# A change to a kernel

A Trainium2 kernel in Tile for eight cores. Each change is traced through the code before it is run; then its result is given, and at the end why.

## The inputs

From the reference program:

~~~python
kernel_name = 'mk_prb_d1_jaxref_r4_309c20'
def setup_float32(seed: int=0):
    np.random.seed(seed)
    _w = jnp.asarray
    def _L0_attn_setup():
        import jax, jax.numpy as jnp
        import numpy as np
        B, T, C = (8, 256, 512)
        def wkv(time_decay, time_first, k, v):
            w = -jnp.exp(time_decay)
            u = time_first
            b, t, c = k.shape
            k_t = jnp.transpose(k, (1, 0, 2))
            v_t = jnp.transpose(v, (1, 0, 2))
            def step(carry, kv):
                p, q, o = carry
                kt, vt = kv
                no = jnp.maximum(o, u + kt)
                A = jnp.exp(o - no)
                Bc = jnp.exp(u + kt - no)
                y = (A * p + Bc * vt) / (A * q + Bc)
                no2 = jnp.maximum(w + o, kt)
                A2 = jnp.exp(w + o - no2)
                B2 = jnp.exp(kt - no2)
                return ((A2 * p + B2 * vt, A2 * q + B2, no2), y)
            init = (jnp.zeros((b, c), k.dtype), jnp.zeros((b, c), k.dtype), jnp.full((b, c), -1e+38, k.dtype))
            _, y = jax.lax.scan(step, init, (k_t, v_t))
            return jnp.transpose(y, (1, 0, 2))
        key = jax.random.key(0)
        k1, k2, k3, k4, k5 = jax.random.split(key, 5)
        x = jax.random.normal(k1, (B, T, C), dtype=jnp.float32)
        W_rvk = jax.random.normal(k2, (3 * C, C), dtype=jnp.float32) / np.sqrt(C).astype(np.float32)
        W_out = jax.random.normal(k3, (C, C), dtype=jnp.float32) / np.sqrt(C).astype(np.float32)
        time_decay = jax.random.normal(k4, (C,), dtype=jnp.float32) * 0.1
        time_first = jax.random.normal(k5, (C,), dtype=jnp.float32) * 0.1
        return {'x': x, 'W_rvk': W_rvk, 'W_out': W_out, 'time_decay': time_decay, 'time_first': time_first}
    _L0_attn_in = _L0_attn_setup()
    def _L0_ffn_setup():
        import jax, jax.numpy as jnp
        import numpy as np
        B, S, H = (2, 512, 512)
        INTER = 256
        N_ROUTED = 8
        ZERO = 4
        TOTAL = N_ROUTED + ZERO
        TOP_K = 2
        SCALE = 1.5
        key = jax.random.key(0)
        k0, k1, k2, k3, k4, k5 = jax.random.split(key, 6)
        w = 0.02
        return {'hidden_states': jax.random.normal(k0, (B, S, H), jnp.float32), 'classifier_w': jax.random.normal(k1, (TOTAL, H), jnp.float32) * w, 'e_score_correction_bias': jax.random.normal(k2, (TOTAL,), jnp.float32) * w, 'gate_w': jax.random.normal(k3, (N_ROUTED, INTER, H), jnp.float32) * w, 'up_w': jax.random.normal(k4, (N_ROUTED, INTER, H), jnp.float32) * w, 'down_w': jax.random.normal(k5, (N_ROUTED, H, INTER), jnp.float32) * w}
    _L0_ffn_in = _L0_ffn_setup()
    _d = {'L0_attn_x': _L0_attn_in['x'], 'L0_attn_W_rvk': _L0_attn_in['W_rvk'], 'L0_attn_W_out': _L0_attn_in['W_out'], 'L0_attn_time_decay': _L0_attn_in['time_decay'], 'L0_attn_time_first': _L0_attn_in['time_first'], 'L0_ffn_classifier_w': _L0_ffn_in['classifier_w'], 'L0_ffn_e_score_correction_bias': _L0_ffn_in['e_score_correction_bias'], 'L0_ffn_gate_w': _L0_ffn_in['gate_w'], 'L0_ffn_up_w': _L0_ffn_in['up_w'], 'L0_ffn_down_w': _L0_ffn_in['down_w']}
    _x0 = _d['L0_attn_x']
    _d['L0_attn_x'] = jax.random.normal(jax.random.fold_in(jax.random.key(0), 1), (1, 2048, 512), dtype=_x0.dtype)
    del _x0
    return _d
def setup_inputs():
    return {k: jnp.asarray(v).astype(jnp.bfloat16) for k, v in setup_float32(0).items()}
~~~

## The kernel

This version passes the check below.

~~~python
from concourse import mybir
import concourse.bass as bass
from concourse.kernels.custom_comms.operand import get_peer_info
from concourse.libnrt import PhysicalAddress
from concourse.masks import make_identity
from concourse.replica_groups import logical_to_physical_core_id
AX = ("core_a", "core_b", "hbm")
ACT = mybir.ActivationFunctionType
ALU = mybir.AluOpType
ENG = mybir.EngineType
X = mybir.AxisListType.X
BF = mybir.dt.bfloat16
F32 = mybir.dt.float32
NEG = -1e38
T = 256
NE = 8
def input_shard_spec():
    return {"L0_attn_x": (None, AX, None)}
def kernel(tc, ins, outs):
    nc = tc.nc
    with (
        tc.sbuf_pool(name="c", bufs=1) as cp,
        tc.sbuf_pool(name="wk", bufs=3) as wk,
        tc.psum_pool(name="po", bufs=1) as po,
        tc.psum_pool(name="pg", bufs=2) as pg,
        tc.psum_pool(name="pm", bufs=2) as pm,
    ):
        with tc.manual_schedule(engines={ENG.PE, ENG.Activation, ENG.DVE, ENG.Pool}):
            body(tc, nc, ins, outs, cp, wk, po, pg, pm)
def body(tc, nc, ins, outs, cp, wk, po, pg, pm):
    V, S, G, PE = nc.vector, nc.scalar, nc.gpsimd, nc.tensor
    out = outs[0]
    x = ins["L0_attn_x"]
    w_rvk, w_out = ins["L0_attn_W_rvk"], ins["L0_attn_W_out"]
    gw, uw, dw = ins["L0_ffn_gate_w"], ins["L0_ffn_up_w"], ins["L0_ffn_down_w"]
    cw, eb = ins["L0_ffn_classifier_w"], ins["L0_ffn_e_score_correction_bias"]
    td, tf = ins["L0_attn_time_decay"], ins["L0_attn_time_first"]
    xr = x[0].rearrange("(a p) d -> p a d", p=128)
    xs = [cp.tile([128, 512], BF, name=f"xs{a}") for a in range(2)]
    small = cp.tile([12, 512], BF, name="small")
    tdr = cp.tile([4, 128], BF, name="tdr")
    tfr = cp.tile([4, 128], BF, name="tfr")
    ebb = cp.tile([128, 12], BF, name="ebb")
    nc.sync.dma_start(out=xs[0][:], in_=xr[:, 0, :])
    nc.sync.dma_start(out=xs[1][:], in_=xr[:, 1, :])
    G.dma_start(out=tdr[:], in_=td[:].rearrange("(a p) -> a p", p=128))
    S.preload_act_table(ACT.Exp)
    wvk = cp.tile([128, 4, 1024], BF, name="wvk")
    wr = cp.tile([128, 4, 512], BF, name="wr")
    wpr = [(wr, 0), (wvk, 0), (wvk, 512)]
    wo = cp.tile([128, 4, 512], BF, name="wo")
    nc.sync.dma_start_transpose(wvk[:, :, 512:1024], w_rvk[1024:1536, :])
    nc.sync.dma_start_transpose(wvk[:, :, 0:512], w_rvk[512:1024, :])
    nc.sync.dma_start_transpose(wr[:], w_rvk[0:512, :])
    gt = [cp.tile([128, 4, 512], BF, name=f"gt{e}") for e in range(NE // 2)]
    ut = [cp.tile([128, 4, 512], BF, name=f"ut{e}") for e in range(NE // 2)]
    d01 = cp.tile([128, 2, 2048], BF, name="d01")
    d23 = [cp.tile([128, 2, 1024], BF, name=f"d{e}") for e in (2, 3)]
    def load_g(e):
        nc.sync.dma_start_transpose(gt[e][:], gw[2 * e : 2 * e + 2].rearrange("e i h -> (e i) h"))
    def load_u(e):
        nc.sync.dma_start_transpose(ut[e][:], uw[2 * e : 2 * e + 2].rearrange("e i h -> (e i) h"))
    def load_d(t, e0, e1):
        nc.sync.dma_start_transpose(t[:], dw[e0:e1].rearrange("e h i -> (e h) i"))
    def dcols(e, j, c0, c1):
        t, e0 = (d01, 0) if e < 4 else (d23[e // 2 - 2], e // 2 * 2)
        return t[:, j, (e - e0) * 512 + c0 : (e - e0) * 512 + c1]
    load_g(0)
    load_u(0)
    gn = cp.tile([128, 4, 512], BF, name="gn")
    nc.sync.dma_start(out=gn[:], in_=gw[2:4].rearrange("e (a p) h -> p (e a) h", p=128))
    ident = cp.tile([128, 128], BF, name="ident")
    junk = cp.tile([128, 512], BF, name="junk")
    V.memset(junk[:], 1.0)
    make_identity(nc, ident[:])
    mhalf = cp.tile([128, 2], F32, name="mhalf")
    G.memset(mhalf[:], -0.5)
    revt = cp.tile([128, T], F32, name="revt")
    G.iota(revt[:], pattern=[[-1, T]], base=T - 1, channel_multiplier=0, allow_small_or_imprecise_dtypes=True)
    fwdt = cp.tile([128, T], F32, name="fwdt")
    G.iota(fwdt[:], pattern=[[1, T]], base=1, channel_multiplier=0, allow_small_or_imprecise_dtypes=True)
    G.dma_start(out=tfr[:], in_=tf[:].rearrange("(a p) -> a p", p=128))
    G.dma_start(out=small[:], in_=cw[:, :])
    G.dma_start(out=ebb[:], in_=eb[:].unsqueeze(0).to_broadcast([128, 12]))
    iota12 = cp.tile([128, 12], F32, name="iota12")
    G.iota(iota12[:], pattern=[[1, 12]], base=0, channel_multiplier=0, allow_small_or_imprecise_dtypes=True)
    tab = cp.tile([128, 3, 16], F32, name="tab")
    mytab = cp.tile([128, 3, 8], F32, name="mytab")
    wd = cp.tile([128, 4, 8], F32, name="wd")
    nloc = cp.tile([128, 4, T + 1], F32, name="nloc")
    G.memset(nloc[:, :, 0], NEG)
    G.memset(tab[:], 0.0)
    G.iota(tab[:, 0, 0:7], pattern=[[-T, 7]], base=6 * T, channel_multiplier=0, allow_small_or_imprecise_dtypes=True)
    G.memset(tab[:, 1, 0:7], 1.0)
    G.memset(tab[:, 2, 7:16], NEG)
    def warm(n):
        for i in range(n):
            pj = pm.tile([128, 512], F32, name="pt")
            PE.matmul(pj[:], junk[:, 0:128], junk[:], start=True, stop=True)
    warm(4)
    st = cp.tile([128, 2, 6], F32, name="st")
    mv = [cp.tile([128, 2], F32, name=f"mv{a}") for a in range(2)]
    var = cp.tile([128, 2], F32, name="var")
    rstd = cp.tile([128, 2], F32, name="rstd")
    xn = [cp.tile([128, 512], BF, name=f"xn{a}") for a in range(2)]
    tdt = cp.tile([128, 4], F32, name="tdt")
    cwt = cp.tile([128, 4, 12], BF, name="cwt")
    pt = pm.tile([128, 4, 256], BF, name="pt")
    PE.transpose(pt[:, 0, 0:4], tdr[:], ident[0:4, 0:4])
    warm(7)
    wdec = cp.tile([128, 4], F32, name="wdec")
    nwdec = cp.tile([128, 4], F32, name="nwdec")
    hu = cp.tile([128, 4], F32, name="hu")
    dk = cp.tile([128, 4, T], F32, name="dk")
    dkf = cp.tile([128, 4, T], F32, name="dkf")
    S.activation(nwdec[:], pt[:, 0, 0:4], ACT.Exp)
    S.mul(wdec[:], nwdec[:], -1.0)
    for c in range(4):
        S.activation(dk[:, c, :], revt[:], ACT.Copy, scale=wdec[:, c : c + 1])
    for c in range(2):
        S.activation(dkf[:, c, :], fwdt[:], ACT.Copy, scale=wdec[:, c : c + 1])
    for a in range(2):
        V.bn_stats(out=st[:, a, :], in_=xs[a][:])
    for a in range(2):
        V.bn_aggr(out=mv[a][:], in_=st[:, a, :])
    for a in range(2):
        V.tensor_scalar_add(var[:, a : a + 1], mv[a][:, 1:2], 1e-5)
    G.tensor_tensor(out=rstd[:], in0=var[:], in1=mhalf[:], op=ALU.pow)
    for a in range(2):
        V.tensor_scalar(out=xn[a][:], in0=xs[a][:], scalar1=mv[a][:, 0:1], scalar2=rstd[:, a : a + 1], op0=ALU.subtract, op1=ALU.mult)
    pid = G.partition_id()
    G.tensor_copy(mytab[:], tab[:, :, bass.ds(7 - pid, 8)])
    xnt = cp.tile([128, 4, T], BF, name="xnt")
    pts = [pm.tile([128, 4, 256], BF, name="pt") for _ in range(2)]
    for a in range(2):
        for c in range(4):
            PE.transpose(pts[c // 2][:, c % 2, a * 128 : (a + 1) * 128], xn[a][:, c * 128 : (c + 1) * 128], ident[:])
    V.tensor_copy(xnt[:, 0:2, :], pts[0][:, 0:2, :])
    S.copy(xnt[:, 2:4, :], pts[1][:, 0:2, :])
    for c in range(2, 4):
        S.activation(dkf[:, c, :], fwdt[:], ACT.Copy, scale=wdec[:, c : c + 1])
    for c in range(4):
        V.scalar_tensor_tensor(out=wd[:, c, :], in0=mytab[:, 0, :], scalar=wdec[:, c : c + 1], in1=mytab[:, 2, :], op0=ALU.mult, op1=ALU.add)
    ksb = cp.tile([128, 4, T], F32, name="ksb")
    vsb = cp.tile([128, 4, T], BF, name="vsb")
    thr = cp.tile([128, 4, T], BF, name="thr")
    def proj(i, h):
        ps = pg.tile([128, 2, T], F32, name="gu"[h])
        for j in range(2):
            w, d0 = wpr[i]
            d0 += (2 * h + j) * 128
            for c in range(4):
                PE.matmul(ps[:, j, :], w[:, c, d0 : d0 + 128], xnt[:, c, :], start=(c == 0), stop=(c == 3))
        return ps
    summ = cp.tile([128, 3, 4], F32, name="summ")
    nego = cp.tile([128, 4], F32, name="nego")
    kd = cp.tile([128, 4, T], F32, name="kd")
    ke = cp.tile([128, 4, T], F32, name="ke")
    scr = cp.tile([128, T], F32, name="scr")
    mc = cp.tile([128, 4, T], F32, name="mc")
    mx = cp.tile([128, 2], F32, name="mx")
    pr = cp.tile([128, 2, 12], F32, name="pr")
    sm = cp.tile([128, 2], F32, name="sm")
    bi = cp.tile([128, 2, 12], F32, name="bi")
    m8 = cp.tile([128, 2, 8], F32, name="m8")
    i8 = cp.tile([128, 2, 8], mybir.dt.uint32, name="i8")
    i8f = cp.tile([128, 2, 8], F32, name="i8f")
    wt = cp.tile([128, 2, 12], F32, name="wt")
    wt2 = cp.tile([128, 2, 12], F32, name="wt2")
    wtb = cp.tile([128, 2, 8], BF, name="wtb")
    wz = cp.tile([128, 2], F32, name="wz")
    mloc = cp.tile([128, 4, T], F32, name="mloc")
    def nscan(c):
        V.tensor_tensor_scan(out=nloc[:, c, 1:], data0=ksb[:, c, :], data1=wdec[:, c : c + 1].to_broadcast([128, T]), initial=NEG, op0=ALU.max, op1=ALU.add)
    for h in range(2):
        hs = slice(2 * h, 2 * h + 2)
        ps = proj(2, h)
        S.copy(ksb[:, hs, :], ps[:])
        G.tensor_tensor(out=mc[:, hs, :], in0=dkf[:, hs, :], in1=ksb[:, hs, :], op=ALU.subtract)
        for c in (2 * h, 2 * h + 1):
            V.tensor_tensor_reduce(out=kd[:, c, :], in0=ksb[:, c, :], in1=dk[:, c, :], scale=1.0, scalar=NEG, op0=ALU.add, op1=ALU.max, accum_out=summ[:, 0, c : c + 1])
        V.tensor_scalar_mul(nego[:, hs], summ[:, 0, hs], -1.0)
    def chunk_q(c):
        S.activation(ke[:, c, :], kd[:, c, :], ACT.Exp, bias=nego[:, c : c + 1], accum_out=summ[:, 1, c : c + 1])
    def chunk_p(h, ps):
        S.copy(vsb[:, 2 * h : 2 * h + 2, :], ps[:])
        for c in (2 * h, 2 * h + 1):
            V.tensor_tensor_reduce(out=scr[:], in0=ke[:, c, :], in1=vsb[:, c, :], scale=1.0, scalar=0.0, op0=ALU.mult, op1=ALU.add, accum_out=summ[:, 2, c : c + 1])
    pt = pm.tile([128, 4, 256], BF, name="pt")
    for c in range(4):
        PE.transpose(pt[:, c, 0:12], small[0:12, c * 128 : (c + 1) * 128], ident[0:12, 0:12])
    PE.transpose(pt[:, 0, 16:20], tfr[:], ident[0:4, 0:4])
    V.tensor_copy(tdt[:], pt[:, 0, 16:20])
    V.tensor_copy(cwt[:], pt[:, :, 0:12])
    G.tensor_tensor(out=hu[:], in0=nwdec[:], in1=tdt[:], op=ALU.subtract)
    G.tensor_scalar_mul(hu[:], hu[:], 0.5)
    chunk_q(0)
    chunk_q(1)
    nscan(0)
    chunk_p(0, proj(1, 0))
    chunk_q(2)
    chunk_q(3)
    vps = proj(1, 1)
    lg = pm.tile([128, 4, 128], F32, name="pt")
    for a in range(2):
        for c in range(4):
            PE.matmul(lg[:, a, 0:12], xnt[:, c, a * 128 : (a + 1) * 128], cwt[:, c, :], start=(c == 0), stop=(c == 3))
    nscan(1)
    V.tensor_reduce(out=mx[:], in_=lg[:, 0:2, 0:12], axis=X, op=ALU.max, negate=True)
    chunk_p(1, vps)
    for a in range(2):
        S.activation(pr[:, a, :], lg[:, a, 0:12], ACT.Exp, bias=mx[:, a : a + 1], accum_out=sm[:, a : a + 1])
    allsum = cp.tile([128, 8, 12], F32, name="allsum")
    with tc.collective(replica_groups=[list(range(8))], shared_outs=[allsum[:]], sems=1) as cc:
        (recv,) = cc.sems
        cc.remote_dma_broadcast_einops(allsum[:], summ[:].rearrange("p a b -> p (a b)"), remote_sem=recv, repeat="R p f -> S p R f")
        cc.wait_inc(recv, 16, acquire=[allsum[:]])
    load_u(1)
    load_d(d01, 0, 4)
    for e in (2, 3):
        load_g(e)
        load_u(e)
        if e == 3:
            nc.sync.dma_start_transpose(wo[:], w_out[:, :])
        load_d(d23[e - 2], 2 * e, 2 * e + 2)
    for h in range(2):
        ps = proj(0, h)
        S.activation(thr[:, 2 * h : 2 * h + 2, :], ps[:], ACT.Tanh, scale=0.5)
    for c in range(2, 4):
        nscan(c)
    for h in range(2):
        hs = slice(2 * h, 2 * h + 2)
        G.tensor_tensor(out=mloc[:, hs, :], in0=nloc[:, hs, 0:T], in1=ksb[:, hs, :], op=ALU.subtract)
    G.tensor_scalar(out=thr[:], in0=thr[:], scalar1=0.5, scalar2=0.5, op0=ALU.mult, op1=ALU.add)
    def route_a():
        V.reciprocal(sm[:], sm[:])
        for a in range(2):
            V.tensor_scalar_mul(pr[:, a, :], pr[:, a, :], sm[:, a : a + 1])
        V.tensor_add(bi[:], pr[:], ebb[:].unsqueeze(1).to_broadcast([128, 2, 12]))
        for a in range(2):
            V.max(out=m8[:, a, :], in_=bi[:, a, :])
        V.tensor_scalar_mul(pr[:], pr[:], 1.5)
        for a in range(2):
            V.max_index(out=i8[:, a, :], in_max=m8[:, a, :], in_values=bi[:, a, :])
    def route_b():
        for a in range(2):
            V.scalar_tensor_tensor(out=wt[:, a, :], in0=iota12[:], scalar=i8f[:, a, 0:1], in1=pr[:, a, :], op0=ALU.is_equal, op1=ALU.mult)
            V.scalar_tensor_tensor(out=wt2[:, a, :], in0=iota12[:], scalar=i8f[:, a, 1:2], in1=pr[:, a, :], op0=ALU.is_equal, op1=ALU.mult)
        V.tensor_add(wt[:], wt[:], wt2[:])
    dg = cp.tile([128, 2, 128], BF, name="dg")
    def route_c():
        V.tensor_copy(wtb[:], wt[:, :, 0:8])
        V.tensor_reduce(out=wz[:], in_=wt[:, :, 8:12], axis=X, op=ALU.add)
        for a in range(2):
            V.tensor_scalar_mul(dg[:, a, :], ident[:], wz[:, a : a + 1])
    wbc = cp.tile([128, NE, T], BF, name="wbc")
    def bcast(e2):
        pb = pm.tile([128, 2, T], F32, name="pt")
        for j in range(2):
            for a in range(2):
                PE.matmul(pb[:, j, a * 128 : (a + 1) * 128], wtb[:, a, 2 * e2 + j : 2 * e2 + j + 1].to_broadcast([128, 128]), ident[:], start=True, stop=True)
        return e2, pb
    def bcast_out(e2, pb):
        S.copy(wbc[:, 2 * e2 : 2 * e2 + 2, :], pb[:])
    acc = [po.tile([128, 512], F32, name=f"acc{a}") for a in range(2)]
    def half_up(e, w, tag, t0, n):
        ps = pg.tile([128, 2, T], F32, name=tag)
        for j in range(2):
            i0 = (e % 2) * 256 + j * 128
            for c in range(4):
                PE.matmul(ps[:, j, 0:n], w[:, c, i0 : i0 + 128], xnt[:, c, t0 : t0 + n], start=(c == 0), stop=(c == 3))
        return ps
    def gate(e, t0=0, n=T):
        return half_up(e, gt[e // 2], "g", t0, n)
    def up(e, t0=0, n=T):
        return half_up(e, ut[e // 2], "u", t0, n)
    def gate_up(e, t0=0, n=T):
        return e, gate(e, t0, n), up(e, t0, n), t0, n
    def act_silu(e, pgt, put, t0, n, last=None):
        s = wk.tile([128, 2, T], BF, name="s")
        h = wk.tile([128, 2, T], BF, name="h")
        S.activation(s[:, :, 0:n], pgt[:, :, 0:n], ACT.Silu)
        V.tensor_mul(h[:, :, 0:n], put[:, :, 0:n], s[:, :, 0:n])
        return weigh(e, h, t0, n, last)
    def weigh(e, h, t0, n, last=None):
        ac = wk.tile([128, 2, T], BF, name="ac", bufs=9)
        (last or G).tensor_tensor(out=ac[:, :, 0:n], in0=h[:, :, 0:n], in1=wbc[:, e, t0 : t0 + n].unsqueeze(1).to_broadcast([128, 2, n]), op=ALU.mult)
        return e, ac, t0, n
    def tanh_act(e, pgt, put, t0, n):
        th = wk.tile([128, 2, T], BF, name="th")
        ub = wk.tile([128, 2, T], BF, name="ub")
        S.activation(th[:], pgt[:], ACT.Tanh, scale=0.5)
        S.activation(ub[:], put[:], ACT.Copy, scale=0.5)
        return e, pgt, th, ub
    def tanh_mul(e, pgt, th, ub):
        h = wk.tile([128, 2, T], BF, name="h")
        V.scalar_tensor_tensor(out=h[:], in0=th[:], scalar=1.0, in1=pgt[:], op0=ALU.add, op1=ALU.mult)
        V.tensor_mul(h[:], h[:], ub[:])
        return e, h, 0, T
    banks = [(acc[0], 0, 0, 512), (acc[1], 1, 0, 256)]
    def residual(b):
        ps, a, c0, c1 = banks[b]
        PE.matmul(ps[:, 0 : c1 - c0], ident[:], xs[a][:, c0:c1], start=True, stop=False)
    def residual_z(b):
        ps, a, c0, c1 = banks[b]
        PE.matmul(ps[:, 0 : c1 - c0], dg[:, a, :], xn[a][:, c0:c1], start=False, stop=False)
    def down(e, ac, t0, n, b, stop=False):
        ps, a, c0, c1 = banks[b]
        o = a * 128 - t0
        for j in range(2):
            PE.matmul(ps[:, 0 : c1 - c0], ac[:, j, o : o + 128], dcols(e, j, c0, c1), start=False, stop=stop and j == 1)
    def down2(x):
        for b in range(len(banks)):
            down(*x, b)
    def wout(b):
        ps, a, c0, c1 = banks[b]
        for c in range(4):
            PE.matmul(ps[:, 0 : c1 - c0], yt[:, c, a * 128 : (a + 1) * 128], wo[:, c, c0:c1], start=False, stop=False)
    asv = allsum[:].rearrange("p r (a c) -> p a c r", a=3)
    oc = cp.tile([128, 4, 8], F32, name="oc")
    O = cp.tile([128, 4], F32, name="O")
    ec = cp.tile([128, 4, 8], F32, name="ec")
    qc = cp.tile([128, 4, 8], F32, name="qc")
    qc2 = cp.tile([128, 4, 8], F32, name="qc2")
    P0 = cp.tile([128, 4], F32, name="P0")
    Q0 = cp.tile([128, 4], F32, name="Q0")
    pfull = cp.tile([128, 4, T + 1], BF, name="pfull")
    qfull = cp.tile([128, 4, T + 1], BF, name="qfull")
    m = cp.tile([128, 4, T], F32, name="m")
    a2 = cp.tile([128, 4, T], BF, name="a2")
    b2 = cp.tile([128, 4, T], BF, name="b2")
    bv = cp.tile([128, 4, T], BF, name="bv")
    sg = cp.tile([128, 4, T], BF, name="sg")
    t1 = cp.tile([128, 4, T], BF, name="t1")
    t2 = cp.tile([128, 4, T], F32, name="t2")
    rec = cp.tile([128, 4, T], BF, name="rec")
    t3 = cp.tile([128, 4, T], BF, name="t3")
    r1 = cp.tile([128, 4, T], F32, name="r1")
    r2 = cp.tile([128, 4, T], F32, name="r2")
    yt = cp.tile([128, 4, T], BF, name="yt")
    def decays_m(h):
        for c in (2 * h, 2 * h + 1):
            V.scalar_tensor_tensor(out=m[:, c, :], in0=mc[:, c, :], scalar=O[:, c : c + 1], in1=mloc[:, c, :], op0=ALU.add, op1=ALU.max)
    def decays(h):
        hs = slice(2 * h, 2 * h + 2)
        S.activation(r1[:, hs, :], m[:, hs, :], ACT.Relu)
        S.activation(b2[:, hs, :], r1[:, hs, :], ACT.Exp, scale=-1.0)
        S.activation(r2[:, hs, :], m[:, hs, :], ACT.Relu, scale=-1.0)
        S.activation(a2[:, hs, :], r2[:, hs, :], ACT.Exp, scale=-1.0)
        G.tensor_tensor(out=bv[:, hs, :], in0=b2[:, hs, :], in1=vsb[:, hs, :], op=ALU.mult)
    def bonus(c):
        S.activation(sg[:, c, :], m[:, c, :], ACT.Tanh, bias=hu[:, c : c + 1], scale=0.5)
    def scan_q(c):
        V.tensor_tensor_scan(out=qfull[:, c, 1:], data0=a2[:, c, :], data1=b2[:, c, :], initial=Q0[:, c : c + 1], op0=ALU.mult, op1=ALU.add)
    def scan_p(c):
        V.tensor_tensor_scan(out=pfull[:, c, 1:], data0=a2[:, c, :], data1=bv[:, c, :], initial=P0[:, c : c + 1], op0=ALU.mult, op1=ALU.add)
        G.tensor_tensor(out=t1[:, c, :], in0=pfull[:, c, 0:T], in1=vsb[:, c, :], op=ALU.subtract)
    def mix_den():
        V.tensor_scalar(out=sg[:], in0=sg[:], scalar1=0.5, scalar2=0.5, op0=ALU.mult, op1=ALU.add)
        V.scalar_tensor_tensor(out=t2[:], in0=qfull[:, :, 0:T], scalar=-1.0, in1=sg[:], op0=ALU.add, op1=ALU.mult)
    def mix_num(h):
        hs = slice(2 * h, 2 * h + 2)
        V.tensor_mul(t1[:, hs, :], t1[:, hs, :], sg[:, hs, :])
        V.tensor_add(t1[:, hs, :], t1[:, hs, :], vsb[:, hs, :])
        V.tensor_mul(t3[:, hs, :], t1[:, hs, :], thr[:, hs, :])
    g0 = gate_up(0)
    pw = [pm.tile([128, 2, 512], BF, name="pt") for _ in range(2)]
    for c in range(4):
        for a in range(4):
            PE.transpose(pw[c // 2][:, c % 2, a * 128 : (a + 1) * 128], gn[:, a, c * 128 : (c + 1) * 128], ident[:])
    g1 = gate_up(1)
    for a in range(2):
        residual(a)
    x0 = tanh_act(*g0)
    for h in range(2):
        S.copy(gt[1][:, 2 * h : 2 * h + 2, :], pw[h][:])
    route_a()
    V.tensor_add(oc[:], asv[:, 0], wd[:])
    V.tensor_copy(i8f[:], i8[:])
    V.tensor_reduce(out=O[:], in_=oc[:], axis=X, op=ALU.max)
    V.tensor_sub(oc[:], oc[:], O[:].unsqueeze(2).to_broadcast([128, 4, 8]))
    decays_m(0)
    S.activation(r1[:, 0:2, :], m[:, 0:2, :], ACT.Relu)
    S.activation(b2[:, 0:2, :], r1[:, 0:2, :], ACT.Exp, scale=-1.0)
    G.tensor_tensor(out=bv[:, 0:2, :], in0=b2[:, 0:2, :], in1=vsb[:, 0:2, :], op=ALU.mult)
    S.activation(ec[:], oc[:], ACT.Exp)
    x1 = tanh_act(*g1)
    S.activation(r2[:, 0:2, :], m[:, 0:2, :], ACT.Relu, scale=-1.0)
    S.activation(a2[:, 0:2, :], r2[:, 0:2, :], ACT.Exp, scale=-1.0)
    h0 = tanh_mul(*x0)
    route_b()
    route_c()
    h1 = tanh_mul(*x1)
    g2 = gate_up(2)
    b0 = bcast(0)
    b1 = bcast(1)
    bcast_out(*b0)
    a0 = weigh(*h0)
    bcast_out(*b1)
    a1 = weigh(*h1)
    x2 = tanh_act(*g2)
    decays_m(1)
    V.tensor_mul(ec[:], ec[:], mytab[:, 1, :].unsqueeze(1).to_broadcast([128, 4, 8]))
    V.tensor_mul(qc[:], ec[:], asv[:, 1])
    V.tensor_mul(qc2[:], ec[:], asv[:, 2])
    V.tensor_reduce(out=Q0[:], in_=qc[:], axis=X, op=ALU.add)
    V.tensor_reduce(out=P0[:], in_=qc2[:], axis=X, op=ALU.add)
    V.tensor_copy(qfull[:, :, 0], Q0[:])
    V.tensor_copy(pfull[:, :, 0], P0[:])
    decays(1)
    scan_q(0)
    scan_q(1)
    h2 = tanh_mul(*x2)
    a2_ = weigh(*h2)
    for a in range(2):
        residual_z(a)
    g3 = gate_up(3)
    scan_p(0)
    scan_p(1)
    x3 = tanh_act(*g3)
    for c in range(4):
        bonus(c)
    scan_q(2)
    scan_q(3)
    h3 = tanh_mul(*x3)
    a3_ = weigh(*h3)
    mix_den()
    scan_p(2)
    scan_p(3)
    down2(a0)
    down2(a1)
    b2_ = bcast(2)
    b3_ = bcast(3)
    bcast_out(*b2_)
    bcast_out(*b3_)
    g4 = gate_up(4)
    x4 = tanh_act(*g4)
    S.preload_act_table_set("natural_log_exp_and_others")
    h4 = tanh_mul(*x4)
    a4_ = weigh(*h4)
    mix_num(0)
    S.activation(t2[:], t2[:], ACT.Ln, bias=1.0)
    S.activation(rec[:], t2[:], ACT.Exp, scale=-1.0)
    S.preload_act_table(ACT.Silu)
    mix_num(1)
    down2(a2_)
    g5 = gate_up(5)
    down2(a3_)
    V.tensor_mul(yt[:], t3[:], rec[:])
    a5_ = act_silu(*g5, last=V)
    of = [[cp.tile([128, 256], BF, name=f"of{a}{i}") for i in range(2)] for a in range(2)]
    g60 = gate_up(6, 0, 128)
    a60 = act_silu(*g60, last=V)
    down2(a4_)
    banks.append((pm.tile([128, 512], F32, name="pt"), 1, 256, 512))
    residual(2)
    residual_z(2)
    for x in (a0, a1, a2_):
        down(*x, 2)
    wout(0)
    g70 = gate_up(7, 0, 128)
    a70 = act_silu(*g70, last=V)
    down(*a5_, 0)
    down(*a60, 0)
    down(*a70, 0, stop=True)
    S.copy(of[0][0][:], acc[0][:, 0:256])
    V.tensor_copy(of[0][1][:], acc[0][:, 256:512])
    g61 = gate_up(6, 128, 128)
    a61 = act_silu(*g61, last=V)
    g71 = gate_up(7, 128, 128)
    a71 = act_silu(*g71, last=V)
    down(*a5_, 1)
    wout(1)
    down(*a61, 1)
    down(*a71, 1, stop=True)
    S.copy(of[1][0][:], banks[1][0][:, 0:256])
    for x in (a3_, a4_, a5_):
        down(*x, 2)
    wout(2)
    down(*a61, 2)
    down(*a71, 2, stop=True)
    S.copy(of[1][1][:], banks[2][0][:, 0:256])
    pieces = ((0, 0), (0, 1), (1, 0), (1, 1))
    groups = ((1, 4), (4, 8))
    every = [[cp.tile([128, r1 - r0, 256], BF, name=f"every{i}{r0}") for r0, r1 in groups] for i in range(len(pieces))]
    outv = out[0].rearrange("(r a p) d -> a p r d", r=8, a=2)
    with tc.collective(replica_groups=[list(range(8))], shared_outs=[t[:] for ts in every for t in ts], sems=2 * len(pieces)) as cc:
        for arm in tc.SwitchCoreId([ENG.Pool, ENG.SP], n=128):
            rank = arm.logical % 8
            base = arm.logical - rank
            def place(r):
                return PhysicalAddress.from_phys(logical_to_physical_core_id(base + r, arm.node_id_4))
            to = get_peer_info(arm.pa, place(0))
            if rank == 0:
                cc.wait_entry_barrier(synchronizes=[t[:] for ts in every for t in ts])
            for i, (a, h) in enumerate(pieces):
                cols = slice(h * 256, h * 256 + 256)
                if rank == 0:
                    nc.sync.dma_start(out=outv[a, :, 0, cols], in_=of[a][h][:])
                for k, (r0, r1) in enumerate(groups):
                    sem = cc.sems[2 * i + k]
                    if rank == 0:
                        total = sum(bin(get_peer_info(place(r), place(0)).peer_dma_mask).count("1") for r in range(r0, r1))
                        cc.wait_inc(sem, total, acquire=[every[i][k][:]])
                        nc.sync.dma_start(out=outv[a, :, r0:r1, cols], in_=every[i][k][:])
                    elif r0 <= rank < r1:
                        cc.remote_dma(
                            every[i][k][:, rank - r0, :],
                            of[a][h][:],
                            remote_sem=sem,
                            pid=to.peer_pid,
                            routing_id=to.peer_routing_id,
                            dma_engine_mask=to.peer_dma_mask,
                        )
~~~

## The check

Each version is built for the chip and then run in the instruction-level simulator with its race detector on. The run must end, and the outputs must be finite and agree with the reference within bounds. A version can fail by a data race, a semaphore race, a deadlock, NaN or inf, wrong values, a read of memory that it has not written, or a refusal by the build. The simulator fills memory that was never written with NaN and refuses most reads of bytes that still belong to an earlier tile. Tile gives a tile its slot at its first write; tiles of one tag take their slots in the order in which the code first writes them, while other ready work may be reordered; a deadlock over slots is found when the kernel is built. The race detector takes semaphore waits and drains, with what follows from them, as order. Queue order serves between TensorE's matmuls and transposes, except in the row-tile case below; on another engine it does not order a compute instruction's write after an earlier compute instruction's read, whatever the distance. It also counts as data races, when nothing orders them, two engines on one PSUM bank and 32-partition quadrant, reads included; two matmuls from different row tiles of one tiling mode into one bank and quadrant; and two Pool instructions in which different Q7 cores both read or both write the same 16 partitions, the cores being counted from each operand's start partition. A wait on an engine's compute instruction covers its earlier compute instructions. Most reads of SBUF or PSUM bytes last written under another tensor's name are refused, padding included.

## Change 1, to the kernel above

~~~diff
--- before.py
+++ after.py
@@ -54,17 +54,15 @@
     nc.sync.dma_start_transpose(wr[:], w_rvk[0:512, :])
     gt = [cp.tile([128, 4, 512], BF, name=f"gt{e}") for e in range(NE // 2)]
     ut = [cp.tile([128, 4, 512], BF, name=f"ut{e}") for e in range(NE // 2)]
-    d01 = cp.tile([128, 2, 2048], BF, name="d01")
-    d23 = [cp.tile([128, 2, 1024], BF, name=f"d{e}") for e in (2, 3)]
+    dt = [cp.tile([128, 2, 1024], BF, name=f"d{e}") for e in range(NE // 2)]
     def load_g(e):
         nc.sync.dma_start_transpose(gt[e][:], gw[2 * e : 2 * e + 2].rearrange("e i h -> (e i) h"))
     def load_u(e):
         nc.sync.dma_start_transpose(ut[e][:], uw[2 * e : 2 * e + 2].rearrange("e i h -> (e i) h"))
-    def load_d(t, e0, e1):
-        nc.sync.dma_start_transpose(t[:], dw[e0:e1].rearrange("e h i -> (e h) i"))
+    def load_d(e):
+        nc.sync.dma_start_transpose(dt[e][:], dw[2 * e : 2 * e + 2].rearrange("e h i -> (e h) i"))
     def dcols(e, j, c0, c1):
-        t, e0 = (d01, 0) if e < 4 else (d23[e // 2 - 2], e // 2 * 2)
-        return t[:, j, (e - e0) * 512 + c0 : (e - e0) * 512 + c1]
+        return dt[e // 2][:, j, e % 2 * 512 + c0 : e % 2 * 512 + c1]
     load_g(0)
     load_u(0)
     gn = cp.tile([128, 4, 512], BF, name="gn")
@@ -216,13 +214,15 @@
         cc.remote_dma_broadcast_einops(allsum[:], summ[:].rearrange("p a b -> p (a b)"), remote_sem=recv, repeat="R p f -> S p R f")
         cc.wait_inc(recv, 16, acquire=[allsum[:]])
     load_u(1)
-    load_d(d01, 0, 4)
-    for e in (2, 3):
-        load_g(e)
-        load_u(e)
-        if e == 3:
-            nc.sync.dma_start_transpose(wo[:], w_out[:, :])
-        load_d(d23[e - 2], 2 * e, 2 * e + 2)
+    load_g(2)
+    load_u(2)
+    load_d(0)
+    load_d(1)
+    load_g(3)
+    load_u(3)
+    load_d(2)
+    nc.sync.dma_start_transpose(wo[:], w_out[:, :])
+    load_d(3)
     for h in range(2):
         ps = proj(0, h)
         S.activation(thr[:, 2 * h : 2 * h + 2, :], ps[:], ACT.Tanh, scale=0.5)
@@ -231,7 +231,6 @@
     for h in range(2):
         hs = slice(2 * h, 2 * h + 2)
         G.tensor_tensor(out=mloc[:, hs, :], in0=nloc[:, hs, 0:T], in1=ksb[:, hs, :], op=ALU.subtract)
-    G.tensor_scalar(out=thr[:], in0=thr[:], scalar1=0.5, scalar2=0.5, op0=ALU.mult, op1=ALU.add)
     def route_a():
         V.reciprocal(sm[:], sm[:])
         for a in range(2):
@@ -247,12 +246,13 @@
             V.scalar_tensor_tensor(out=wt[:, a, :], in0=iota12[:], scalar=i8f[:, a, 0:1], in1=pr[:, a, :], op0=ALU.is_equal, op1=ALU.mult)
             V.scalar_tensor_tensor(out=wt2[:, a, :], in0=iota12[:], scalar=i8f[:, a, 1:2], in1=pr[:, a, :], op0=ALU.is_equal, op1=ALU.mult)
         V.tensor_add(wt[:], wt[:], wt2[:])
-    dg = cp.tile([128, 2, 128], BF, name="dg")
     def route_c():
         V.tensor_copy(wtb[:], wt[:, :, 0:8])
         V.tensor_reduce(out=wz[:], in_=wt[:, :, 8:12], axis=X, op=ALU.add)
-        for a in range(2):
-            V.tensor_scalar_mul(dg[:, a, :], ident[:], wz[:, a : a + 1])
+    res = [cp.tile([128, 512], F32, name=f"res{a}") for a in range(2)]
+    def residual(a):
+        G.tensor_scalar_mul(res[a][:], xn[a][:], wz[:, a : a + 1])
+        G.tensor_tensor(out=res[a][:], in0=res[a][:], in1=xs[a][:], op=ALU.add)
     wbc = cp.tile([128, NE, T], BF, name="wbc")
     def bcast(e2):
         pb = pm.tile([128, 2, T], F32, name="pt")
@@ -298,17 +298,12 @@
         V.tensor_mul(h[:], h[:], ub[:])
         return e, h, 0, T
     banks = [(acc[0], 0, 0, 512), (acc[1], 1, 0, 256)]
-    def residual(b):
-        ps, a, c0, c1 = banks[b]
-        PE.matmul(ps[:, 0 : c1 - c0], ident[:], xs[a][:, c0:c1], start=True, stop=False)
-    def residual_z(b):
-        ps, a, c0, c1 = banks[b]
-        PE.matmul(ps[:, 0 : c1 - c0], dg[:, a, :], xn[a][:, c0:c1], start=False, stop=False)
     def down(e, ac, t0, n, b, stop=False):
+        start = e == 0
         ps, a, c0, c1 = banks[b]
         o = a * 128 - t0
         for j in range(2):
-            PE.matmul(ps[:, 0 : c1 - c0], ac[:, j, o : o + 128], dcols(e, j, c0, c1), start=False, stop=stop and j == 1)
+            PE.matmul(ps[:, 0 : c1 - c0], ac[:, j, o : o + 128], dcols(e, j, c0, c1), start=start and j == 0, stop=stop and j == 1)
     def down2(x):
         for b in range(len(banks)):
             down(*x, b)
@@ -356,7 +351,6 @@
         V.tensor_tensor_scan(out=pfull[:, c, 1:], data0=a2[:, c, :], data1=bv[:, c, :], initial=P0[:, c : c + 1], op0=ALU.mult, op1=ALU.add)
         G.tensor_tensor(out=t1[:, c, :], in0=pfull[:, c, 0:T], in1=vsb[:, c, :], op=ALU.subtract)
     def mix_den():
-        V.tensor_scalar(out=sg[:], in0=sg[:], scalar1=0.5, scalar2=0.5, op0=ALU.mult, op1=ALU.add)
         V.scalar_tensor_tensor(out=t2[:], in0=qfull[:, :, 0:T], scalar=-1.0, in1=sg[:], op0=ALU.add, op1=ALU.mult)
     def mix_num(h):
         hs = slice(2 * h, 2 * h + 2)
@@ -369,8 +363,6 @@
         for a in range(4):
             PE.transpose(pw[c // 2][:, c % 2, a * 128 : (a + 1) * 128], gn[:, a, c * 128 : (c + 1) * 128], ident[:])
     g1 = gate_up(1)
-    for a in range(2):
-        residual(a)
     x0 = tanh_act(*g0)
     for h in range(2):
         S.copy(gt[1][:, 2 * h : 2 * h + 2, :], pw[h][:])
@@ -384,6 +376,10 @@
     S.activation(b2[:, 0:2, :], r1[:, 0:2, :], ACT.Exp, scale=-1.0)
     G.tensor_tensor(out=bv[:, 0:2, :], in0=b2[:, 0:2, :], in1=vsb[:, 0:2, :], op=ALU.mult)
     S.activation(ec[:], oc[:], ACT.Exp)
+    G.tensor_tensor(out=ec[:], in0=ec[:], in1=mytab[:, 1, :].unsqueeze(1).to_broadcast([128, 4, 8]), op=ALU.mult)
+    G.tensor_tensor(out=qc[:], in0=ec[:], in1=asv[:, 1], op=ALU.mult)
+    G.tensor_tensor(out=qc2[:], in0=ec[:], in1=asv[:, 2], op=ALU.mult)
+    G.tensor_scalar(out=thr[:], in0=thr[:], scalar1=0.5, scalar2=0.5, op0=ALU.mult, op1=ALU.add)
     x1 = tanh_act(*g1)
     S.activation(r2[:, 0:2, :], m[:, 0:2, :], ACT.Relu, scale=-1.0)
     S.activation(a2[:, 0:2, :], r2[:, 0:2, :], ACT.Exp, scale=-1.0)
@@ -391,35 +387,31 @@
     route_b()
     route_c()
     h1 = tanh_mul(*x1)
+    decays_m(1)
+    V.tensor_reduce(out=Q0[:], in_=qc[:], axis=X, op=ALU.add)
+    V.tensor_reduce(out=P0[:], in_=qc2[:], axis=X, op=ALU.add)
     g2 = gate_up(2)
     b0 = bcast(0)
     b1 = bcast(1)
     bcast_out(*b0)
+    G.tensor_copy(qfull[:, :, 0], Q0[:])
+    G.tensor_copy(pfull[:, :, 0], P0[:])
     a0 = weigh(*h0)
     bcast_out(*b1)
     a1 = weigh(*h1)
     x2 = tanh_act(*g2)
-    decays_m(1)
-    V.tensor_mul(ec[:], ec[:], mytab[:, 1, :].unsqueeze(1).to_broadcast([128, 4, 8]))
-    V.tensor_mul(qc[:], ec[:], asv[:, 1])
-    V.tensor_mul(qc2[:], ec[:], asv[:, 2])
-    V.tensor_reduce(out=Q0[:], in_=qc[:], axis=X, op=ALU.add)
-    V.tensor_reduce(out=P0[:], in_=qc2[:], axis=X, op=ALU.add)
-    V.tensor_copy(qfull[:, :, 0], Q0[:])
-    V.tensor_copy(pfull[:, :, 0], P0[:])
     decays(1)
     scan_q(0)
     scan_q(1)
     h2 = tanh_mul(*x2)
     a2_ = weigh(*h2)
-    for a in range(2):
-        residual_z(a)
     g3 = gate_up(3)
     scan_p(0)
     scan_p(1)
     x3 = tanh_act(*g3)
     for c in range(4):
         bonus(c)
+    G.tensor_scalar(out=sg[:], in0=sg[:], scalar1=0.5, scalar2=0.5, op0=ALU.mult, op1=ALU.add)
     scan_q(2)
     scan_q(3)
     h3 = tanh_mul(*x3)
@@ -427,8 +419,6 @@
     mix_den()
     scan_p(2)
     scan_p(3)
-    down2(a0)
-    down2(a1)
     b2_ = bcast(2)
     b3_ = bcast(3)
     bcast_out(*b2_)
@@ -443,43 +433,38 @@
     S.activation(rec[:], t2[:], ACT.Exp, scale=-1.0)
     S.preload_act_table(ACT.Silu)
     mix_num(1)
+    down2(a0)
+    g5 = gate_up(5)
+    down2(a1)
     down2(a2_)
-    g5 = gate_up(5)
     down2(a3_)
+    banks.append((pm.tile([128, 512], F32, name="pt"), 1, 256, 512))
+    for x in (a0, a1, a2_, a3_):
+        down(*x, 2)
     V.tensor_mul(yt[:], t3[:], rec[:])
     a5_ = act_silu(*g5, last=V)
+    for a in range(2):
+        residual(a)
     of = [[cp.tile([128, 256], BF, name=f"of{a}{i}") for i in range(2)] for a in range(2)]
-    g60 = gate_up(6, 0, 128)
-    a60 = act_silu(*g60, last=V)
+    g6 = gate_up(6)
+    a6_ = act_silu(*g6, last=V)
     down2(a4_)
-    banks.append((pm.tile([128, 512], F32, name="pt"), 1, 256, 512))
-    residual(2)
-    residual_z(2)
-    for x in (a0, a1, a2_):
-        down(*x, 2)
     wout(0)
     g70 = gate_up(7, 0, 128)
     a70 = act_silu(*g70, last=V)
     down(*a5_, 0)
-    down(*a60, 0)
+    down(*a6_, 0)
     down(*a70, 0, stop=True)
-    S.copy(of[0][0][:], acc[0][:, 0:256])
-    V.tensor_copy(of[0][1][:], acc[0][:, 256:512])
-    g61 = gate_up(6, 128, 128)
-    a61 = act_silu(*g61, last=V)
+    for h in range(2):
+        V.tensor_add(of[0][h][:], acc[0][:, h * 256 : h * 256 + 256], res[0][:, h * 256 : h * 256 + 256])
     g71 = gate_up(7, 128, 128)
     a71 = act_silu(*g71, last=V)
-    down(*a5_, 1)
-    wout(1)
-    down(*a61, 1)
-    down(*a71, 1, stop=True)
-    S.copy(of[1][0][:], banks[1][0][:, 0:256])
-    for x in (a3_, a4_, a5_):
-        down(*x, 2)
-    wout(2)
-    down(*a61, 2)
-    down(*a71, 2, stop=True)
-    S.copy(of[1][1][:], banks[2][0][:, 0:256])
+    for b in (1, 2):
+        down(*a5_, b)
+        down(*a6_, b)
+        wout(b)
+        down(*a71, b, stop=True)
+        V.tensor_add(of[1][b - 1][:], banks[b][0][:, 0:256], res[1][:, b * 256 - 256 : b * 256])
     pieces = ((0, 0), (0, 1), (1, 0), (1, 1))
     groups = ((1, 4), (4, 8))
     every = [[cp.tile([128, r1 - r0, 256], BF, name=f"every{i}{r0}") for r0, r1 in groups] for i in range(len(pieces))]
~~~

### Trace

1. The hunks in order.
 - Tiles `d01` [128,2,2048] and `d23` (two of [128,2,1024]) become `dt`, four of [128,2,1024]; `load_d(e)` and `dcols` are reindexed.
 - DMA order after the first collective: u1, g2, u2, d0, d1, g3, u3, d2, wo, d3.
 - The Pool rescale of `thr` moves from before `route_a` to after the new `qc2` line.
 - `dg` goes; `res` (two [128,512] F32) and a Pool `residual(a)` come; the PE functions `residual` and `residual_z` go.
 - `down` sets `start=start and j == 0` with `start = e == 0`.
 - The `sg` rescale moves from V in `mix_den` to G after the bonus loop.
 - `ec`, `qc`, `qc2` products move to G; `Q0`/`P0` reductions move earlier; the column-0 copies move to G.
 - `decays_m(1)` moves before `g2`.
 - `down2(a0)`, `down2(a1)` move after `mix_num(1)`; the third bank is appended earlier.
 - Expert 6 runs full width; the output evacuation adds `res` on V.

2. Does `dt` cover the same data? `load_d(e)` transposes `dw[2e:2e+2]` as [(e h)=1024, i=256] into [128,2,1024]. For e=0, `dcols(0,j,0,512)` gives columns 0:512 of dt[0]; e=3 gives dt[1] columns 512:1024; e=7 with c0=256, c1=512 gives dt[3] columns 768:1024. Old d01 for e=3 gave 1536:2048 of a four-expert row, the same matrix. `load_d(0..3)` are all issued, and g2, g3, u1, u2, u3 are each issued once; g1 still comes from `gn`. The name `dt` is not used elsewhere as a local, since `mybir.dt` is an attribute. Closed.

3. Space: d01 plus d23 is 8192+8192 bytes; dt is 4*4096=16384 bytes, the same. `dg` was 512 bytes, and `res` adds 4096, so growth is 3584 bytes. The total: xs 2048, small 1024, tdr/tfr 512, ebb 24 and similar; wvk 8192, wr 4096, wo 4096; gt 16384, ut 16384, dt 16384, gn 4096; ident 256, junk 1024, revt/fwdt 2048, nloc 4112, xn 2048, dk/dkf 8192, xnt 2048, ksb 4096, vsb 2048, thr 2048, kd/ke 8192, scr 1024, mc 4096, mloc 4096, allsum 384, wbc 4096. That is about 123 KB. The scan tiles add pfull/qfull 4112, m 4096, a2, b2, bv, sg, t1, rec, t3, yt 16384, t2, r1, r2 12288: about 37 KB. `every` is 4*7*512=14336, of 2048, res 4096; wk: s, h, th, ub at 3*1024 each 12288 and ac 9*1024. Near 202 KB in decimal, against the roughly 208 KiB (212992 bytes) that the Trainium skill's SBUF page calls usable. The gap is about 10 KB, so no byte count is forced.

4. `ac` has bufs=9. Allocations: a0..a5_ six, then a6_, a70, a71: nine. Before: a60, a70, a61, a71 made ten, needing a reuse. All nine now hold distinct slots. `act_silu` allocates s and h for 5, 6, 70, 71 with three slots each, read by V soon after. No cycle there.

5. PSUM: po holds 2 banks, pg tags g and u at 2 each is 4, pm tag pt is 2: 8 in total. The third bank is taken from `pt` after `down2(a3_)`. The last pt users before it: b0, b1, b2_, b3_. The bank takes the slot of b2_, whose reader is `bcast_out(*b2_)`, well earlier on S. No pt tile is written afterwards, so no one waits for it. Closed.

6. Is every accumulation group started? acc[0]: the first matmul is `down2(a0)` with e=0, j=0, start=True over 512 columns; then j=1 accumulates. When `down2(a0)` runs, `banks` has two entries, so bank 1 (256 columns) is started too. The third gets `down(*x, 2)` for a0 first, start=True. PE is in the manual schedule, so these are issued in order, and the PSUM page states matmuls complete in program order. Every bank receives a0..a3_: acc by down2, bank 2 by the loop.

7. After the append, `down2(a4_)` walks `len(banks)` = 3, so bank 2 gets a4_ as well. Bank 0: a0–a4, wout, a5, a6, a70 stop. Banks 1 and 2: a0–a4, a5, a6, wout, a71 stop. Offsets: bank 0 a=0, `o = 0-0`; for a6_ t0=0, a=1 gives o=128, slice 128:256, inside 256; a71 t0=128 gives o=0. a70 t0=0, a=0 gives o=0. Each expert is counted once per bank.

8. Residual: wanted is xs + wz*xn. `residual` writes res = xn*wz on Pool, then adds xs. xn, wz, xs are SBUF, so Pool is allowed. The scalar is [128,1] F32. The second Pool instruction reads res partitions that the same Q7 core wrote; the start partition is 0 in both. Tile tracks the read after write. wz is set by V in `route_c` well before. V adds PSUM acc and SBUF res into bf16 `of`: one PSUM input. Columns: of[0][h] uses h*256; of[1][b-1] uses (b-1)*256. Matching.

9. Pool product `ec`: S writes ec, then G multiplies in place by mytab with a broadcast, in the same shape that V used. `asv[:, 1]` is a permuted [128,4,8] view of allsum; legal as elementwise SBUF. Does allsum arrive first? `cc.wait_inc(recv, 16, acquire=[allsum[:]])` covers it, and `oc` on V reads the same tile earlier. Both G and V reads are tracked by Tile.

10. Q0, P0 reductions on V sit after `h1`, waiting on G's qc, qc2. Could V and G wait on each other? Queue order on G: bv half 0, ec, qc, qc2, thr, then copies of qfull column 0, weigh a0. ec on S needs oc, issued on V before `decays_m(0)`. S's next, `x1`, does not need G. No cycle: G's copies need V's reduces, V's reduces need qc and qc2.

11. `qfull[:, :, 0]` is written by G, then scan_q writes columns 1: only, reading Q0. `mix_den` reads columns 0:T, after both. `pfull` column 0 is read by the t1 step on G. The G copy follows the reduce by tracked semaphore. Strided 4-element F32 to BF writes are legal.

12. `sg`: bonus on S writes all four chunks, then G rescales in place over [128,4,256], then V's `mix_den` reads sg. `mix_num` also reads it. G's a3_ weigh follows; it needs h3 on V, issued before mix_den. No cycle. `thr` rescale: S Tanh wrote it earlier; V's t3 reads after. The scale 0.5, 0.5 is applied once.

13. `decays_m(1)` earlier reads O, mc and mloc chunks 2, 3, mloc on G from nscan(2), nscan(3); G issues mloc before the qc work. S uses m through `decays(1)`, later. m halves 0 are untouched.

14. PE waits: `down2(a0)` follows bcast(2) and g4 now, so acc waits are later; weigh a0..a3_ do not depend on it. g5 needs pg slots: g tile of g3 freed by tanh_mul(x3), u by ub. `down2(a1)` after g5 waits for d0 and a1 only. g6 needs g4's slots, freed by h4. g70 needs g5's, freed by act_silu(g5), which V issues after yt; yt needs mix_num and rec, none of which needs later PE. g71 needs g6's, freed by a6_. wout(0) needs yt and wo. None cyclic.

15. DMA order: sync is outside the manual schedule's engine set, and Tile orders transposes against the collective. Consumers take them by semaphore; wo ahead of d3 only changes timing.

16. Forecast: nothing found fails. The riskiest new access is the accumulation start that the removed `residual` used to give; `start=start and j == 0` with e=0 first in every bank closes it. The SBUF sum is the remaining small doubt, and it leaves several kilobytes.

Verdict before the run: it passes the check (chance of passing: 88 in 100).

### Result

The version passed the check.

## Why change 1 passed

A near version read memory that it had not written, or went out of bounds:

~~~text
concourse.bass_interp.WorkerFailure: Worker process crashed during simulation: 1 (exit code 1), 2 (exit code 1), 3 (exit code 1), 4 (exit code 1), 5 (exit code 1), 6 (exit code 1), 7 (exit code 1), 8 (exit code 1)
Worker 1 raised RuntimeError: Attempt to read data for sbuf tensor Q0_399 (id: 84) accessed memory that's uninitialized
(The other workers' errors are in this exception's `raised`, and on stderr.)
~~~

From that version to this one:

~~~diff
--- before.py
+++ after.py
@@ -388,4 +388,7 @@
     route_c()
     h1 = tanh_mul(*x1)
+    decays_m(1)
+    V.tensor_reduce(out=Q0[:], in_=qc[:], axis=X, op=ALU.add)
+    V.tensor_reduce(out=P0[:], in_=qc2[:], axis=X, op=ALU.add)
     g2 = gate_up(2)
     b0 = bcast(0)
@@ -398,7 +401,4 @@
     a1 = weigh(*h1)
     x2 = tanh_act(*g2)
-    decays_m(1)
-    V.tensor_reduce(out=Q0[:], in_=qc[:], axis=X, op=ALU.add)
-    V.tensor_reduce(out=P0[:], in_=qc2[:], axis=X, op=ALU.add)
     decays(1)
     scan_q(0)
~~~

The place most easily broken is the move of the column-0 copies to Pool, `G.tensor_copy(qfull[:, :, 0], Q0[:])` and `G.tensor_copy(pfull[:, :, 0], P0[:])`. They now stand between `bcast_out(*b0)` and `a0 = weigh(*h0)`. They are right only because `V.tensor_reduce(out=Q0[:], in_=qc[:], axis=X, op=ALU.add)` and its `P0` twin are written earlier in the code, just before `g2 = gate_up(2)`. The dependence of a copy on the reduce then exists, and Tile makes Pool wait for Vector.

In the near version the reduces stood after `x2 = tanh_act(*g2)`, behind the copies. Tile derives dependences from the order of accesses in the code, so a read written ahead of the first write has no producer to wait for. The run stopped with "sbuf tensor Q0_399 (id: 84) accessed memory that's uninitialized". The message names the tensor and not the instruction, but the code leaves only the `qfull` copy as the reader, since the `scan_q` calls, the only other readers of `Q0`, stood behind the reduce on the same engine. The same fault on `P0` was not run on its own.

The deciding rule is the checker's refusal of unwritten bytes, given by the message. That each reduce precedes its copy is read from the code.

On a chip. No chip run of this version is shown, and a pass in the simulator leaves that open.

The trace in hindsight. The forecast was right. Step 10 placed the reduces after `h1` and noted that the copies on Pool need them. Step 11 closed the point with "The G copy follows the reduce by tracked semaphore." Step 16 named the accumulation start as the riskiest access instead; the near version's run points to the `Q0` copy. In step 15 `wo` ahead of the last `load_d` is no change: it stood there before too. The pass settles the SBUF doubt of steps 3 and 16 for the build, and shows that the slot waits of step 14 form no cycle there. Step 15 rested on how Tile orders transposes against the collective, not on a printed wait.

To carry over. When a copy moves to another engine and to an earlier place in Tile code, check that the instruction which first writes its source stands ahead of it in the code, because a read written before its producer gets no wait.
